# Reordering of the per-tile work on the Vector and Pool queues in the software-pipelined tokenizer/attention loop

A Trainium2 kernel in raw Bass, reviewed for correctness before it was run.

## The reference

~~~python
import numpy as np
import jax
import jax.numpy as jnp
def _softmax(x, axis=-1):
    return jax.nn.softmax(x, axis=axis)
def _gelu(x):
    return jax.nn.gelu(x, approximate=True)
def _silu(x):
    return jax.nn.silu(x)
def _sigmoid(x):
    return jax.nn.sigmoid(x)
def _layernorm(x, axis=-1, eps=1e-05):
    m = jnp.mean(x, axis=axis, keepdims=True)
    v = jnp.var(x, axis=axis, keepdims=True)
    return (x - m) / jnp.sqrt(v + eps)
def _scatter_add(tgt, idx, src, axis=0):
    return tgt.at[idx].add(src)
def _segment_sum(src, seg, n):
    return jax.ops.segment_sum(src, seg, n)
kernel_name = 'mk_vit_tower_d1_tok_img1024_r4_202159'
def setup_inputs(seed: int=0):
    np.random.seed(seed)
    _w = jnp.asarray
    def _rec_inputs():
        import jax
        import jax.numpy as jnp
        _rk = jax.random.key(seed)
        x = -0.00016672 + 0.999947 * jax.random.normal(jax.random.fold_in(_rk, 1), (64, 3, 96, 96), jnp.float32)
        return x
    x = _rec_inputs()
    def _L0_tok_setup():
        import jax, jax.numpy as jnp
        import numpy as np
        B, C, H, W = (64, 3, 96, 96)
        P = 16
        NP = H // P * (W // P)
        PD = C * P * P
        ED = 256
        NCLS = 1
        def _layernorm(x, g, b, eps=1e-05):
            mu = jnp.mean(x, axis=-1, keepdims=True)
            var = jnp.mean(jnp.square(x - mu), axis=-1, keepdims=True)
            return (x - mu) * jax.lax.rsqrt(var + eps) * g + b
        key = jax.random.key(seed)
        ks = jax.random.split(key, 8)
        x = jax.random.normal(ks[0], (B, C, H, W), dtype=jnp.float32)
        ln1_g = jnp.ones((PD,), jnp.float32)
        ln1_b = jnp.zeros((PD,), jnp.float32)
        W_proj = jax.random.normal(ks[1], (PD, ED), jnp.float32) / np.sqrt(PD)
        b_proj = jnp.zeros((ED,), jnp.float32)
        ln2_g = jnp.ones((ED,), jnp.float32)
        ln2_b = jnp.zeros((ED,), jnp.float32)
        cls_token = jax.random.normal(ks[2], (1, NCLS, ED), jnp.float32)
        pos_emb = jax.random.normal(ks[3], (1, NP + NCLS, ED), jnp.float32)
        return {'x': x, 'ln1_g': ln1_g, 'ln1_b': ln1_b, 'W_proj': W_proj, 'b_proj': b_proj, 'ln2_g': ln2_g, 'ln2_b': ln2_b, 'cls_token': cls_token, 'pos_emb': pos_emb}
    _L0_tok_all = _L0_tok_setup()
    _L0_tok_in = {k: v for k, v in _L0_tok_all.items() if k in ('ln1_g', 'ln1_b', 'W_proj', 'b_proj', 'ln2_g', 'ln2_b', 'cls_token', 'pos_emb')}
    del _L0_tok_all
    def _L0_attn_setup():
        import jax, jax.numpy as jnp
        import numpy as np
        B, L, H = (8, 512, 256)
        MASK_IDENTITY = True
        key = jax.random.key(seed)
        ks = jax.random.split(key, 7)
        s = 1.0 / np.sqrt(H)
        return {'x': jax.random.normal(ks[0], (B, L, H), dtype=jnp.float32), 'Wq': jax.random.uniform(ks[1], (H, H), jnp.float32, -s, s), 'bq': jax.random.uniform(ks[2], (H,), jnp.float32, -s, s), 'Wk': jax.random.uniform(ks[3], (H, H), jnp.float32, -s, s), 'bk': jax.random.uniform(ks[4], (H,), jnp.float32, -s, s), 'Wv': jax.random.uniform(ks[5], (H, H), jnp.float32, -s, s), 'bv': jax.random.uniform(ks[6], (H,), jnp.float32, -s, s)}
    _L0_attn_all = _L0_attn_setup()
    _L0_attn_in = {k: v for k, v in _L0_attn_all.items() if k in ('Wq', 'bq', 'Wk', 'bk', 'Wv', 'bv')}
    del _L0_attn_all
    def _L0_ffn_setup():
        import jax, jax.numpy as jnp
        from jax import lax
        import numpy as np
        B, S, D, H, DO, E, K = (4, 512, 256, 1024, 256, 8, 2)
        CAP_FACTOR = 1.5
        LN_EPS = 1e-05
        key = jax.random.key(seed)
        ks = jax.random.split(key, 8)
        s_in = 1.0 / np.sqrt(D)
        s_h = 1.0 / np.sqrt(H)
        return {'x': jax.random.normal(ks[0], (B, S, D), dtype=jnp.float32), 'router_w': jax.random.normal(ks[1], (D, E), dtype=jnp.float32) * s_in, 'router_b': jnp.zeros((E,), dtype=jnp.float32), 'w1': jax.random.normal(ks[2], (E, D, H), dtype=jnp.float32) * s_in, 'b1': jnp.zeros((E, H), dtype=jnp.float32), 'w2': jax.random.normal(ks[3], (E, H, DO), dtype=jnp.float32) * s_h, 'b2': jnp.zeros((E, DO), dtype=jnp.float32), 'ln_g': jnp.ones((DO,), dtype=jnp.float32), 'ln_b': jnp.zeros((DO,), dtype=jnp.float32)}
    _L0_ffn_all = _L0_ffn_setup()
    _L0_ffn_in = {k: v for k, v in _L0_ffn_all.items() if k in ('router_w', 'router_b', 'w1', 'b1', 'w2', 'b2', 'ln_g', 'ln_b')}
    del _L0_ffn_all
    return {'x': x, 'L0_tok_ln1_g': _L0_tok_in['ln1_g'], 'L0_tok_ln1_b': _L0_tok_in['ln1_b'], 'L0_tok_W_proj': _L0_tok_in['W_proj'], 'L0_tok_b_proj': _L0_tok_in['b_proj'], 'L0_tok_ln2_g': _L0_tok_in['ln2_g'], 'L0_tok_ln2_b': _L0_tok_in['ln2_b'], 'L0_tok_cls_token': _L0_tok_in['cls_token'], 'L0_tok_pos_emb': _L0_tok_in['pos_emb'], 'L0_attn_Wq': _L0_attn_in['Wq'], 'L0_attn_bq': _L0_attn_in['bq'], 'L0_attn_Wk': _L0_attn_in['Wk'], 'L0_attn_bk': _L0_attn_in['bk'], 'L0_attn_Wv': _L0_attn_in['Wv'], 'L0_attn_bv': _L0_attn_in['bv'], 'L0_ffn_router_w': _L0_ffn_in['router_w'], 'L0_ffn_router_b': _L0_ffn_in['router_b'], 'L0_ffn_w1': _L0_ffn_in['w1'], 'L0_ffn_b1': _L0_ffn_in['b1'], 'L0_ffn_w2': _L0_ffn_in['w2'], 'L0_ffn_b2': _L0_ffn_in['b2'], 'L0_ffn_ln_g': _L0_ffn_in['ln_g'], 'L0_ffn_ln_b': _L0_ffn_in['ln_b']}
def reference(x, L0_tok_ln1_g, L0_tok_ln1_b, L0_tok_W_proj, L0_tok_b_proj, L0_tok_ln2_g, L0_tok_ln2_b, L0_tok_cls_token, L0_tok_pos_emb, L0_attn_Wq, L0_attn_bq, L0_attn_Wk, L0_attn_bk, L0_attn_Wv, L0_attn_bv, L0_ffn_router_w, L0_ffn_router_b, L0_ffn_w1, L0_ffn_b1, L0_ffn_w2, L0_ffn_b2, L0_ffn_ln_g, L0_ffn_ln_b):
    import jax
    import jax.numpy as jnp
    def _L0_tok_ref(x, ln1_g, ln1_b, W_proj, b_proj, ln2_g, ln2_b, cls_token, pos_emb):
        import jax, jax.numpy as jnp
        import numpy as np
        B, C, H, W = (64, 3, 96, 96)
        P = 16
        NP = H // P * (W // P)
        PD = C * P * P
        ED = 256
        NCLS = 1
        def _layernorm(x, g, b, eps=1e-05):
            mu = jnp.mean(x, axis=-1, keepdims=True)
            var = jnp.mean(jnp.square(x - mu), axis=-1, keepdims=True)
            return (x - mu) * jax.lax.rsqrt(var + eps) * g + b
        b = x.shape[0]
        h, w = (H // P, W // P)
        patches = x.reshape(b, C, h, P, w, P)
        patches = patches.transpose(0, 2, 4, 3, 5, 1).reshape(b, h * w, P * P * C)
        z = _layernorm(patches, ln1_g, ln1_b)
        z = jnp.einsum('bnp,pe->bne', z, W_proj) + b_proj
        z = _layernorm(z, ln2_g, ln2_b)
        cls = jnp.broadcast_to(cls_token, (b, NCLS, ED))
        z = jnp.concatenate([cls, z], axis=1)
        z = z + pos_emb
        return z
    def _L0_attn_ref(x, Wq, bq, Wk, bk, Wv, bv):
        import jax, jax.numpy as jnp
        import numpy as np
        B, L, H = (8, 512, 256)
        MASK_IDENTITY = True
        q = jnp.einsum('blh,oh->blo', x, Wq) + bq
        k = jnp.einsum('blh,oh->blo', x, Wk) + bk
        v = jnp.einsum('blh,oh->blo', x, Wv) + bv
        hidden = q.shape[-1]
        attn = jnp.einsum('blh,bmh->blm', q / hidden, k)
        if MASK_IDENTITY:
            mask_value = -jnp.finfo(attn.dtype).max
            eye = jnp.eye(attn.shape[-1], dtype=bool)
            attn = jnp.where(eye[None, :, :], mask_value, attn)
        attn = jax.nn.softmax(attn, axis=-1)
        return jnp.einsum('blm,bmh->blh', attn, v)
    def _L0_ffn_ref(x, router_w, router_b, w1, b1, w2, b2, ln_g, ln_b):
        import jax, jax.numpy as jnp
        from jax import lax
        import numpy as np
        B, S, D, H, DO, E, K = (4, 512, 256, 1024, 256, 8, 2)
        CAP_FACTOR = 1.5
        LN_EPS = 1e-05
        Bx, Sx, Dx = x.shape
        N = Bx * Sx
        capacity = max(int(N * CAP_FACTOR / E), K)
        logits = jnp.einsum('bsd,de->bse', x, router_w) + router_b
        probs = jax.nn.softmax(logits, axis=-1)
        topv, topi = lax.top_k(probs, K)
        topv = topv / topv.sum(axis=-1, keepdims=True)
        flat_i = topi.reshape(-1)
        flat_v = topv.reshape(-1)
        mask = flat_i[None, :] == jnp.arange(E)[:, None]
        prio = jnp.where(mask, flat_v[None, :], -1.0)
        pv, pp = lax.top_k(prio, capacity)
        valid = pv > 0.0
        tok = jnp.where(valid, pp // K, 0)
        w = jnp.where(valid, pv, 0.0)
        x_flat = x.reshape(N, Dx)
        xin = x_flat[tok]
        h = jax.nn.gelu(jnp.einsum('ecd,edh->ech', xin, w1) + b1[:, None, :], approximate=False)
        out_e = jnp.einsum('ech,eho->eco', h, w2) + b2[:, None, :]
        out_e = out_e * w[..., None]
        out = jnp.zeros((N, DO), dtype=x.dtype)
        out = out.at[tok.reshape(-1)].add(out_e.reshape(-1, DO))
        out = out.reshape(Bx, Sx, DO)
        mu = out.mean(axis=-1, keepdims=True)
        var = out.var(axis=-1, keepdims=True)
        out = (out - mu) / jnp.sqrt(var + LN_EPS) * ln_g + ln_b
        return out
    h = _L0_tok_ref(x, L0_tok_ln1_g, L0_tok_ln1_b, L0_tok_W_proj, L0_tok_b_proj, L0_tok_ln2_g, L0_tok_ln2_b, L0_tok_cls_token, L0_tok_pos_emb)
    h = h + _L0_attn_ref(_layernorm(h, axis=-1), L0_attn_Wq, L0_attn_bq, L0_attn_Wk, L0_attn_bk, L0_attn_Wv, L0_attn_bv)
    h = h + _L0_ffn_ref(_layernorm(h, axis=-1), L0_ffn_router_w, L0_ffn_router_b, L0_ffn_w1, L0_ffn_b1, L0_ffn_w2, L0_ffn_b2, L0_ffn_ln_g, L0_ffn_ln_b)
    return h
_drawn_inputs = setup_inputs
def setup_inputs(seed=0):
    import zlib
    import numpy as np
    out = dict(_drawn_inputs(seed))
    spreads = {'L0_tok_ln1_g': (1.0, 0.2),
     'L0_tok_ln1_b': (0.0, 0.1),
     'L0_tok_b_proj': (0.0, 0.1),
     'L0_tok_ln2_g': (1.0, 0.2),
     'L0_tok_ln2_b': (0.0, 0.1),
     'L0_ffn_router_b': (0.0, 0.1),
     'L0_ffn_b1': (0.0, 0.1),
     'L0_ffn_b2': (0.0, 0.1),
     'L0_ffn_ln_g': (1.0, 0.2),
     'L0_ffn_ln_b': (0.0, 0.1)}
    factors = {'L0_attn_bq': 24.774, 'L0_attn_bk': 64.0}
    for name, (base, spread) in spreads.items():
        noise = np.random.default_rng([zlib.crc32(name.encode()), seed]).standard_normal(out[name].shape)
        drawn = base * np.exp(spread * noise) if base else spread * noise
        out[name] = jnp.asarray(drawn.astype(out[name].dtype))
    for name, factor in factors.items():
        out[name] = (out[name] * factor).astype(out[name].dtype)
    return out
~~~

## The kernel before

This version passed the check below.

Parts that the change does not touch are left out, as marked.

~~~python
from contextlib import ExitStack
import concourse.bass as bass
from concourse import mybir
fp32 = mybir.dt.float32
fp32r = mybir.dt.float32r
bf16 = mybir.dt.bfloat16
i32 = mybir.dt.int32
u32 = mybir.dt.uint32
u16 = mybir.dt.uint16
ALU = mybir.AluOpType
ACT = mybir.ActivationFunctionType
AX = mybir.AxisListType
EPS = 1e-5
MASKED = -3.0e38
def rep(ap, dim, n):
    shape = list(ap.shape)
    shape[dim] = n
    return ap.broadcast_to(shape)
def vit_tower(nc, x, ln1_g, ln1_b, w_proj, b_proj, ln2_g, ln2_b, cls_token, pos_emb,
              wq_t, bq, wk_t, bk, wv_t, bv, router_w, router_b, w1, b1, w2, b2, ln_g, ln_b, out):
    IMAGES, PATCHES, PD = x.shape
    ED = w_proj.shape[1]
    L = PATCHES + 1
    PER = 128 // L
    P = 112
    TILES = -(-IMAGES // PER)
    LIVE_LAST = (IMAGES - PER * (TILES - 1)) * L
    PC = PD // 128
    EC = ED // 128
    E, _, HID = w1.shape
    HC = HID // 128
    CAP = int(IMAGES * L * 1.5 / E)
    JT = -(-CAP // P)
    SLOTS = JT * P
    COLS = E * JT
    PAD = 24
    Q = 2 * TILES
    HALF = PD // 2
    TRASH = Q * P
    WAYS = 16
    SHIFTS = [12, 8, 4, 0]
    ctx = ExitStack()
    with ctx:
        def sb(name, shape, dt=fp32):
            return ctx.enter_context(nc.sbuf_tensor(name, shape, dt))
        def sem(name):
            return ctx.enter_context(nc.semaphore(name))
        x2_rows = nc.dram_tensor("x2_rows", [TILES * P, ED], fp32, kind="Internal").ap()
        y_rows = nc.dram_tensor("y_rows", [TRASH + COLS * P, ED], fp32, kind="Internal").ap()
# ... lines 50 to 89 left out
        ZT = 14
        FILLS = -(-Q // ZT)
        zero = scratch
        GATES = PAD * P
# ... lines 94 to 105 left out
        hstat = sb("hstat", [P, 6])
        hmv = sb("hmv", [P, 2])
        x1 = sb("x1", [P, 2, ED])
        x1T = sb("x1T", [128, 2, EC * P])
        qkT = sb("qkT", [128, 2 * EC, P])
# ... lines 111 to 115 left out
        psumr = sb("psumr", [P, 2])
        rinv = sb("rinv", [P, 1])
        probT = sb("probT", [P, P])
        gstat = sb("gstat", [P, 6])
        gmv = sb("gmv", [P, 2])
        x2 = sb("x2", [P, 2, ED])
        x2T = sb("x2T", [128, EC * P])
        rs = sb("rs", [P, 4, 3])
        H = sb("H", [P, TILES, ED])
        LG = sb("LG", [P, E, TILES])
# ... lines 126 to 137 left out
        V = sb("V", [P, E, PAD])
# ... lines 139 to 180 left out
        WS = EC * HID
# ... lines 182 to 200 left out
        pz = ctx.enter_context(nc.psum_tensor("pz", [128, 2, 512], fp32))
        pall = ctx.enter_context(nc.psum_tensor("pall", [128, 6, 512], fp32))
# ... lines 203 to 208 left out
        x_in = [sem("x_in0"), sem("x_in1")]
        x_st = sem("x_st"); x_mv = sem("x_mv"); x_rs0 = sem("x_rs0"); x_rs = sem("x_rs"); x_nb = sem("x_nb"); x_n = sem("x_n")
        xT_ps = sem("xT_ps"); xT_sb = sem("xT_sb"); z_ps = sem("z_ps"); xT_lo = sem("xT_lo"); wp_hi = sem("wp_hi"); c_zb = sem("c_zb")
        z_st = sem("z_st"); z_mv = sem("z_mv"); z_rs0 = sem("z_rs0"); z_rs = sem("z_rs"); z_n = sem("z_n")
        h_g = sem("h_g"); h_ok = sem("h_ok")
        h_st = sem("h_st"); h_mv = sem("h_mv"); h_rs0 = sem("h_rs0"); h_rs = sem("h_rs"); x1_ok = sem("x1_ok")
        x1T_ps = sem("x1T_ps"); x1T_sb = sem("x1T_sb"); qk_ps = sem("qk_ps"); v_ps = sem("v_ps")
        qk_sb = sem("qk_sb"); v_sb = sem("v_sb"); s_ps = sem("s_ps"); s_msk = sem("s_msk"); s_nmx = sem("s_nmx")
        p_ok = sem("p_ok"); pT_ps = sem("pT_ps"); pT_sb = sem("pT_sb"); o_ps = sem("o_ps")
        r_inv = sem("r_inv"); g_h = sem("g_h"); g_st = sem("g_st"); g_mv = sem("g_mv")
        g_rs0 = sem("g_rs0"); g_rs = sem("g_rs"); x2_ok = sem("x2_ok")
        x2_out = [sem("x2_out0"), sem("x2_out1")]
        x2T_ps = sem("x2T_ps"); x2T_sb = sem("x2T_sb"); l_ps = sem("l_ps"); l_sb = sem("l_sb")
# ... lines 222 to 244 left out
        turn = {}
        def plain(eng, *waits):
            for w, n in waits:
                need(eng, w, n)
# ... lines 249 to 252 left out
        N_W, N_G, N_A, N_L = 16 * 4, 16 * 4 * PER, 16 * 8, 16 * 4
        SKEW = 5
        STEPS = TILES + SKEW
# ... lines 256 to 265 left out
        def at(t):
            return t if isinstance(t, int) else bass.ds(t, 1)
        def tile_of(buf, t):
            if isinstance(t, int):
                return buf[:, t, :]
# ... lines 271 to 278 left out
        def _(sp):
# ... lines 280 to 299 left out
            def step(i, par):
                t = i + 2
                if live(t):
                    need(sp, x_n, i + 1)
                    load_x(t, par)
                t = i - 4
                if live(t):
                    need(sp, x2_ok, t + 1)
                    dram = x2_v[:, at(t), :]
                    if isinstance(t, int):
                        dram = x2_v[:, t:t + 1, :]
                    sp.dma_start(dram, x2[:, par:par + 1, :]).then_inc(x2_out[par], 16)
                if isinstance(i, int) and i == 1:
                    load(c_l, lng[:, :], rep(ln_g, 0, P))
                    load(c_l, lnb[:, :], rep(ln_b, 0, P))
                    load(c_l, b1t[:, :], b1)
                    load(c_l, b2b[:, :, :].rearrange("p a b -> p (a b)"), rep(b2, 0, P))
                if isinstance(i, int) and 0 <= i - 2 < FILLS:
                    if i == 2:
                        sp.wait_ge(s_xz, 2)
# ... lines 320 to 326 left out
            def load_w2(e):
                src = w2[e:e + 1] if isinstance(e, int) else w2[bass.ds(e, 1)]
                sp.dma_start(w2r[:, :, :], src.rearrange("a (k p) o -> p (a k) o", p=128)).then_inc(w2_in, 16)
            sp.wait_ge(x_n, TILES)
            sp.wait_ge(xT_ps, TILES)
            sp.wait_ge(z_ps, TILES)
# ... lines 333 to 343 left out
            PAIRS = TILES // 2
# ... lines 345 to 380 left out
        def _(act):
# ... lines 382 to 389 left out
            def norm_x(t, par):
                need(act, x_nb, t + 1)
                need(act, xT_ps, t - 1)
                nc.scalar.activation(xn[:, par, :], xin[:, par, :], ACT.Identity, bias=rs[:, 0, 2:3],
                                     scale=rs[:, 0, 1:2]).then_inc(x_n, 1)
            act.wait_ge(c_w, N_W)
            for c in range(PC):
# ... lines 397 to 407 left out
            def step(i, par):
                t = i - 3
                if live(t):
                    need(act, s_nmx, t + 1)
                    need(act, pT_ps, t)
                    need(act, r_inv, t - 1)
                    nc.scalar.activation(prob[:, :], masked[:, :], ACT.Exp, bias=nmax[:, 0:1], scale=1.0 / ED,
                                         accum_out=psumr[:, (par + 1) % 2:(par + 1) % 2 + 1]).then_inc(p_ok, 1)
                t = i
                if live(t):
                    need(act, xT_ps, t + 1)
                    need(act, z_ps, t)
                    nc.scalar.copy(xnTh.rearrange("p (b r) -> p b r", b=2), pz[:, :, 0:3 * P]).then_inc(xT_sb, 1)
                if isinstance(i, int) and i == 2:
                    act.wait_ge(c_a, N_A)
                t = i - 2
# ... lines 424 to 439 left out
                if live(t):
                    need(act, x1T_ps, t + 1)
                    need(act, v_ps, t - 1)
                    nc.scalar.copy(x1T[:, (par + 1) % 2, :], bank(6)[:, 0:EC * P]).then_inc(x1T_sb, 1)
# ... lines 444 to 492 left out
            def first_choice(q, par, k, first=False):
# ... lines 494 to 496 left out
                if not first:
                    act.wait_ge(c_ok, t - 1)
                nc.scalar.activation(ya[:, k, :], tile_of(yin, t * 2), ACT.Copy,
                                     scale=col(wtok[:, 0, :], t)).then_inc(a_ok, 1)
            def scaled(q, k, first=False):
# ... lines 502 to 527 left out
        def _(pe):
# ... lines 529 to 535 left out
            def step(i, par):
                odd = (par + 1) % 2
                t = i
                if live(t):
                    need(pe, x_n, t + 1)
                    need(pe, xT_lo, t)
                    for c in range(PC):
                        m = nc.tensor.transpose(bank(c // 3)[:, (c % 3) * P:(c % 3 + 1) * P],
                                                xn[:, par, c * 128:(c + 1) * 128], ident[0:P, 0:P])
                    m.then_inc(xT_ps, 1)
                if isinstance(i, int) and i == 2:
                    pe.wait_ge(c_a, N_A)
                t = i - 2
# ... lines 549 to 570 left out
                if live(t):
                    need(pe, x2T_sb, t + 1)
                    need(pe, l_sb, t)
                    need(pe, g_h, t + 2 if not isinstance(t, int) else min(t + 2, TILES))
                    for c in range(EC):
                        m = nc.tensor.matmul(bank(7)[0:P, 0:E], x2T[:, c * P:(c + 1) * P], rw[:, c, :],
                                             start=(c == 0), stop=(c == EC - 1))
                    m.then_inc(l_ps, 1)
                t = i
                if isinstance(i, int) and i == 0:
                    pe.wait_ge(c_dve, 2)
                if live(t):
# ... lines 583 to 591 left out
                if live(t):
                    need(pe, pT_sb, t + 1)
                    need(pe, v_sb, t + 1)
                    need(pe, l_sb, t - 1)
                    need(pe, g_h, t)
                    nc.tensor.matmul(bank(7)[0:P, 0:ED], probT[:, :], v[:, odd, :], start=True, stop=True)\
                        .then_inc(o_ps, 1)
                t = i - 2
# ... lines 600 to 607 left out
                if live(t):
                    need(pe, x1_ok, t + 1)
                    need(pe, x1T_sb, t)
                    for c in range(EC):
                        m = nc.tensor.transpose(bank(6)[:, c * P:(c + 1) * P],
                                                x1[:, odd, c * 128:(c + 1) * 128], ident[0:P, 0:P])
                    m.then_inc(x1T_ps, 1)
                t = i - 4
                if live(t):
                    need(pe, x2_ok, t + 1)
                    if not isinstance(t, int) or t + 3 <= TILES:
                        need(pe, v_sb, t + 3)
# ... lines 620 to 624 left out
            pe.wait_ge(l_sb, TILES)
            pe.wait_ge(g_h, TILES)
            pe.wait_ge(x2T_sb, TILES)
            pe.wait_ge(c_pool, 4)
# ... lines 629 to 694 left out
            expert(E - 1, 1, last=True)
        @block.vector
        def _(dve):
            V_ = nc.vector
            V_.memset(xin[:, :, :], 0.0).then_inc(s_xz, 1)
            V_.memset(g2m[:, :], 0.0)
            V_.memset(posb[:, :], 0.0)
            V_.memset(posadd[:, :], 0.0).then_inc(s_zero, 1)
            V_.memset(V[:, :, :], 0.0)
            dve.wait_ge(c_w, N_W)
            dve.wait_ge(c_pool, 1)
            V_.tensor_copy(ln1bb[:, :, :], rep(ln1b[:, :].rearrange("p (c a) -> p c a", a=1), 2, 2)).then_inc(c_dve, 1)
            def stats_x(t, par):
                need(dve, x_mv, t)
                three = 48
                if isinstance(t, int):
                    n = sum(min(PER, IMAGES - PER * s) for s in range(par, t + 1, 2))
                    dve.wait_ge(x_in[par], 16 * n)
                else:
                    dve.wait_ge(x_in[par], (t - par + 2) * (three // 2))
                for hlf in range(2):
                    m = V_.bn_stats(xstat[:, hlf, :], xin[:, par, hlf * HALF:(hlf + 1) * HALF])
                m.then_inc(x_st, 1)
                plain(dve, (x_st, t + 1), (x_nb, t))
                V_.bn_aggr(xmv[:, :], xstat[:, :, :].rearrange("p a b -> p (a b)")).then_inc(x_mv, 1)
            stats_x(0, 0)
            dve.wait_ge(wp_hi, 1)
            for c in range(PC):
                V_.scalar_tensor_tensor(wpl[:, c, :], wproj[:, c, :], ln1g[:, c:c + 1], wph[:, c, :].bitcast(fp32),
                                        ALU.mult, ALU.subtract)
            dve.wait_ge(c_pe, 1)
            V_.tensor_copy(zb[:, :], bank(2)[0:2, 0:ED]).then_inc(c_zb, 1)
            dve.wait_ge(c_zb, 1)
            V_.tensor_copy(zbh[:, :], zb[:, :]).then_inc(c_zb, 1)
            dve.wait_ge(c_zb, 2)
            V_.tensor_tensor(zb[:, :], zb[:, :], zbh[:, :].bitcast(fp32), ALU.subtract).then_inc(c_zb, 1)
            V_.tensor_scalar(zbm[:, :], zbh[:, :].bitcast(fp32), ident[0:2, 0:1], None, ALU.mult).then_inc(c_zb, 1)
            dve.wait_ge(c_zb, 4)
            V_.scalar_tensor_tensor(zbias[:, :], zb[:, :], ident[0:2, 1:2], zbm[:, :], ALU.mult, ALU.add)\
                .then_inc(c_dve, 1)
            def step(i, par):
                odd = (par + 1) % 2
                masked_t, z_t, g_t, h_t = i - 3, i - 1, i - 4, i - 1
                if live(masked_t):
                    t = masked_t
                    if isinstance(t, int) and t == 0:
                        dve.wait_ge(c_pool, 2)
                    plain(dve, (s_ps, t + 1), (p_ok, t), (s_nmx, t))
                    V_.tensor_tensor_reduce(masked[:, :], bank(5)[0:P, 0:P], amask[:, :], 1.0, MASKED,
                                            ALU.add, ALU.max, smax[:, 0:1]).then_inc(s_msk, 1)
                if live(g_t):
                    need(dve, o_ps, g_t + 1)
                    need(dve, g_h, g_t)
                    V_.reciprocal(rinv[:, :], psumr[:, par:par + 1]).then_inc(r_inv, 1)
                if live(masked_t):
                    need(dve, s_msk, masked_t + 1)
                    V_.tensor_scalar(nmax[:, :], smax[:, :], -1.0 / ED, None, ALU.mult).then_inc(s_nmx, 1)
                if live(z_t):
                    t = z_t
                    need(dve, z_rs, t + 1)
                    need(dve, h_g, t)
                    V_.tensor_scalar(zn[:, :], bank(2)[0:P, 0:ED], zmv[:, 0:1], rs[:, 1, 1:2],
                                     ALU.subtract, ALU.mult).then_inc(z_n, 1)
                if live(g_t):
                    t = g_t
                    need(dve, r_inv, t + 1)
                    V_.scalar_tensor_tensor(tile_of(H, t), bank(7)[0:P, 0:ED], rinv[:, 0:1], tile_of(H, t),
                                            ALU.mult, ALU.add).then_inc(g_h, 1)
                t = i
                if live(t):
                    need(dve, xT_sb, t + 1)
                    V_.tensor_tensor(xnTl.rearrange("p (b r) -> p b r", b=2), pz[:, :, 0:3 * P],
                                     xnTh.bitcast(fp32).rearrange("p (b r) -> p b r", b=2),
                                     ALU.subtract).then_inc(xT_lo, 1)
                if live(g_t):
                    t = g_t
                    plain(dve, (g_h, t + 1), (g_mv, t))
                    V_.bn_stats(gstat[:, :], tile_of(H, t)).then_inc(g_st, 1)
                t = i - 2
                if live(t):
                    if isinstance(t, int) and t == 0:
                        dve.wait_ge(c_a, N_A)
                    need(dve, v_ps, t + 1)
                    need(dve, o_ps, t - 1)
                    V_.tensor_tensor(v[:, par, :], bank(4)[0:P, 0:ED], bvb[:, :], ALU.add).then_inc(v_sb, 1)
                if live(g_t):
                    t = g_t
                    plain(dve, (g_st, t + 1), (x2_ok, t))
                    V_.bn_aggr(gmv[:, :], gstat[:, :]).then_inc(g_mv, 1)
                if live(h_t):
                    t = h_t
                    plain(dve, (h_ok, t + 1))
                    V_.bn_stats(hstat[:, :], tile_of(H, t)).then_inc(h_st, 1)
                t = i - 5
                if live(t):
                    need(dve, l_ps, t + 1)
                    V_.tensor_tensor(LG[:, :, at(t)] if not isinstance(t, int) else LG[:, :, t:t + 1],
                                     bank(7)[0:P, 0:E].rearrange("p (e a) -> p e a", a=1),
                                     rbb[:, :].rearrange("p (e a) -> p e a", a=1), ALU.add).then_inc(l_sb, 1)
                if live(h_t):
                    t = h_t
                    plain(dve, (h_st, t + 1), (x1_ok, t))
                    V_.bn_aggr(hmv[:, :], hstat[:, :]).then_inc(h_mv, 1)
                if isinstance(i, int) and i == 0:
                    stats_x(1, 1)
                t = i + 2
                if live(t):
                    stats_x(t, par)
                t = i - 1
                if live(t):
                    need(dve, h_rs, t + 1)
                    need(dve, x1T_ps, t - 1)
                    V_.tensor_scalar(x1[:, odd, :], tile_of(H, t), hmv[:, 0:1], rs[:, 2, 1:2],
                                     ALU.subtract, ALU.mult).then_inc(x1_ok, 1)
                t = i - 4
                if live(t):
                    need(dve, g_rs, t + 1)
                    need(dve, x2T_ps, t - 1)
                    if isinstance(t, int):
                        need(dve, x2_out[par], 16 * (t // 2))
                    else:
                        need(dve, x2_out[par], (t - par) * 8)
                    V_.tensor_scalar(x2[:, par, :], tile_of(H, t), gmv[:, 0:1], rs[:, 3, 1:2],
                                     ALU.subtract, ALU.mult).then_inc(x2_ok, 1)
                if isinstance(i, int) and i == 0:
                    dve.wait_ge(c_g, N_G)
                    V_.tensor_tensor(posb[:, :], posb[:, :], posadd[:, :], ALU.add).then_inc(c_dve, 1)
                if isinstance(i, int) and i == 1:
                    V_.memset(zero[:, :], 0.0).then_inc(s_xz, 1)
                if isinstance(i, int) and i == 6:
                    dve.wait_ge(c_pool, 4)
                    V_.tensor_scalar(thi[:, 0:1], pidx[:, :], WAYS - 1, None, ALU.bitwise_and).then_inc(c_zb, 1)
                    dve.wait_ge(c_zb, 5)
                    V_.tensor_copy(way[:, :], thi[:, 0:1]).then_inc(c_zb, 1)
                    dve.wait_ge(c_zb, 6)
                    for k, sh in enumerate(SHIFTS):
                        unit, nxt = 2.0 ** sh, 2.0 ** SHIFTS[k + 1] if k + 1 < len(SHIFTS) else 0.0
                        V_.tensor_scalar(nextd[:, k:k + 1], way[:, :], nxt - unit, -unit, ALU.mult, ALU.add)
                t = i
                if live(t):
                    need(dve, z_ps, t + 1)
                    need(dve, z_n, t)
                    V_.bn_stats(zstat[:, :], bank(2)[0:P, 0:ED]).then_inc(z_st, 1)
                t = i
                if live(t):
                    plain(dve, (z_st, t + 1))
                    V_.bn_aggr(zmv[:, :], zstat[:, :]).then_inc(z_mv, 1)
            pipeline(dve, step, 7, 19)
            seq = 0
            def link(inst):
                nonlocal seq
                seq += 1
                inst.then_inc(d_seq, 1)
                dve.wait_ge(d_seq, seq)
            def over_e(a):
                return a.rearrange("p e t -> p t e")
            def per_tile(a):
                return rep(a.rearrange("p (a t) -> p a t", a=1), 1, E)
            dve.wait_ge(l_sb, TILES)
            scores = LG
            for k, oh in enumerate((oh1, oh2)):
                link(V_.tensor_reduce(m12[:, k, :], over_e(scores[:, :, :]), AX.X, ALU.max))
                link(V_.tensor_tensor(eqm[:, :, :], scores[:, :, :], per_tile(m12[:, k, :]), ALU.is_equal))
                link(V_.tensor_tensor(eqm[:, :, :], eqm[:, :, :], erev[:, :, :], ALU.mult))
                link(V_.tensor_reduce(f12[:, k, :], over_e(eqm[:, :, :]), AX.X, ALU.max))
                link(V_.tensor_tensor(oh[:, :, :], eqm[:, :, :], per_tile(f12[:, k, :]), ALU.is_equal))
                if k == 0:
                    link(V_.scalar_tensor_tensor(lg2[:, :, :].rearrange("p e t -> p (e t)"),
                                                 oh1[:, :, :].rearrange("p e t -> p (e t)"), MASKED,
                                                 LG[:, :, :].rearrange("p e t -> p (e t)"), ALU.mult, ALU.add))
                    scores = lg2
            V_.tensor_tensor(dl[:, :], m12[:, 1, :], m12[:, 0, :], ALU.subtract).then_inc(r_dl, 1)
            dve.wait_ge(r_ed, 1)
            link(V_.tensor_scalar(dl[:, :], ed[:, :], 1.0, None, ALU.add))
            link(V_.reciprocal(gate[:, 0, :], dl[:, :]))
            link(V_.tensor_tensor(gate[:, 0, :], gate[:, 0, :], valid[:, :], ALU.mult))
            link(V_.tensor_tensor(gate[:, 1, :], gate[:, 0, :], ed[:, :], ALU.mult))
            V_.tensor_tensor(V[:, :, 0:TILES], oh1[:, :, :], per_tile(gate[:, 0, :]), ALU.mult)
            link(V_.tensor_tensor(V2[:, :, :], oh2[:, :, :], per_tile(gate[:, 1, :]), ALU.mult))
            link(V_.tensor_tensor(V[:, :, 0:TILES], V[:, :, 0:TILES], V2[:, :, :], ALU.add))
            dve.wait_ge(s_fill, 16 * FILLS)
            for k in range(2):
# ... lines 877 to 920 left out
            posf = pos[:, :, :, :].rearrange("p s e t -> p (s e t)")
            link(V_.tensor_tensor(posf, tincl[:, :, :].rearrange("p a t -> p (a t)"), bank(3)[0:P, 0:n], ALU.subtract))
            link(V_.tensor_tensor(posf, posf, bank(2)[0:P, 0:n], ALU.add))
            above = rep(tincl[:, 0:E, TILES - 1:TILES], 2, TILES)
# ... lines 925 to 939 left out
            BIG = 1.5 * 2.0 ** 23
# ... lines 941 to 958 left out
            link(V_.scalar_tensor_tensor(drow[:, :], bank(4)[0:P, 0:COLS], float(Q), kch[:, :], ALU.mult, ALU.add))
            link(V_.tensor_scalar(idf[:, :], drow[:, :], float(Q), 0.0, ALU.subtract, ALU.max))
            link(V_.tensor_copy(gidx[:, :], idf[:, :]))
            V_.tensor_scalar(gidx[:, :], gidx[:, :], 1, None, ALU.logical_shift_right).then_inc(r_idx, 1)
            link(V_.scalar_tensor_tensor(drow[:, :], drow[:, :], -float(Q), empty[:, :], ALU.add, ALU.add))
            V_.tensor_copy(didx[:, :], drow[:, :]).then_inc(r_idx, 1)
            def h_split(e, k):
# ... lines 966 to 968 left out
                dve.wait_ge(h_hi, u + 1)
                V_.tensor_tensor(hl[:, k, :], hr[:, k % 2, :], hh[:, k, :].bitcast(fp32), ALU.subtract)\
                    .then_inc(h_lo, 1)
            def x_low(e):
                dve.wait_ge(x_hi, e + 1)
                V_.tensor_tensor(xgl[:, :, :], pall[:, 2:4, 0:SLOTS], xgh[:, :, :].bitcast(fp32), ALU.subtract)\
                    .then_inc(x_lo, 1)
            def w1_low(e):
                dve.wait_ge(w1_hi, e + 1)
                V_.tensor_tensor(w1l[:, :, :], w1r[:, :, :], w1h[:, :, :].bitcast(fp32), ALU.subtract)\
                    .then_inc(w1_lo, 1)
            def take_y(e, par, first, last):
                if not first:
                    dve.wait_ge(y_out[par], e_count(e, par, 16 * JT) - 16 * JT)
                for j in range(JT):
                    if j == 1 and not last:
                        w1_low(e + 1)
                    dve.wait_ge(y_ps, e * JT + j + 1)
# ... lines 987 to 1004 left out
            def summed(q, par, first=False):
                for k in range(2):
                    t = q * 2 + k
                    dve.wait_ge(a_ok, t + 1)
                    if not first:
                        dve.wait_ge(c_d, t - 1)
                    V_.scalar_tensor_tensor(yc[:, k, :], tile_of(yin, t * 2 + 1), col(wtok[:, 1, :], t), ya[:, k, :],
                                            ALU.mult, ALU.add).then_inc(c_ok, 1)
                for k in range(2):
# ... lines 1014 to 1016 left out
                for k in range(2):
                    t = q * 2 + k
                    plain(dve, (c_st, t + 1)) if first else plain(dve, (c_st, t + 1), (c_rs0, q))
                    V_.bn_aggr(ymv[:, k, :], ystat[:, k, :]).then_inc(c_mv, 1)
                for k in range(2):
                    t = q * 2 + k
# ... lines 1023 to 1025 left out
                    V_.scalar_tensor_tensor(yd[:, k, :], yc[:, k, :], ymv[:, k, 0:1], lng[:, :],
                                            ALU.subtract, ALU.mult).then_inc(c_d, 1)
            summed(0, 0, True)
            with dve.Fori(0, (TILES // 2 - 1) // 2) as j:
# ... lines 1030 to 1032 left out
        def _(pool):
            G = nc.gpsimd
# ... lines 1035 to 1052 left out
                                     pattern=[[0, L]], channel_multiplier=1))
                link(G.affine_select(out=blk, in_=blk, compare_op=ALU.is_ge, fill=MASKED, base=hi_ - 1,
                                     pattern=[[0, L]], channel_multiplier=-1))
            G.affine_select(out=amask[:, :], in_=amask[:, :], compare_op=ALU.not_equal, fill=MASKED, base=0,
                            pattern=[[-1, P]], channel_multiplier=1).then_inc(c_pool, 1)
            pool.wait_ge(c_pool, 2)
            def rstd(slot, mv, ready, n, mid, done):
                plain(pool, (ready, n))
                G.tensor_scalar(rs[:, slot, 0:1], mv[:, 1:2], EPS, None, ALU.add).then_inc(mid, 1)
                need(pool, mid, n)
                G.tensor_tensor(rs[:, slot, 1:2], rs[:, slot, 0:1], neghalf[:, :], ALU.pow).then_inc(done, 1)
            def scale_x(t):
                rstd(0, xmv, x_mv, t + 1, x_rs0, x_rs)
                plain(pool, (x_rs, t + 1))
                G.tensor_scalar(rs[:, 0, 2:3], xmv[:, 0:1], rs[:, 0, 1:2], -1.0, ALU.mult, ALU.mult).then_inc(x_nb, 1)
            scale_x(0)
            def masks_table():
                G.memset(onesf[:, :], 1.0)
                link(G.memset(onesb[:, :], 1.0))
                G.affine_select(out=below[:, :], in_=onesb[:, :], compare_op=ALU.is_gt, fill=0.0, base=0,
                                pattern=[[1, 128]], channel_multiplier=-1)
                g3 = grp[:, :].rearrange("p (e w) -> p e w", w=WAYS)
                link(G.affine_select(out=g3, in_=onesb[:, :].rearrange("p (e w) -> p e w", w=WAYS), compare_op=ALU.is_ge,
                                     fill=0.0, base=0, pattern=[[-WAYS, E], [0, WAYS]], channel_multiplier=1))
                link(G.affine_select(out=g3, in_=g3, compare_op=ALU.is_ge, fill=0.0, base=WAYS - 1,
                                     pattern=[[WAYS, E], [0, WAYS]], channel_multiplier=-1))
                G.affine_select(out=pick[:, :], in_=onesf[:, 0:E], compare_op=ALU.is_equal, fill=0.0, base=0,
                                pattern=[[-WAYS, E]], channel_multiplier=1).then_inc(c_pool, 1)
            def live_table():
                link(G.memset(valid[:, :], 1.0))
                G.affine_select(out=valid[:, TILES - 1:TILES], in_=valid[:, TILES - 1:TILES], compare_op=ALU.is_gt,
                                fill=0.0, base=LIVE_LAST, pattern=[[0, 1]], channel_multiplier=-1)
                G.affine_select(out=valid[:, 0:TILES - 1], in_=valid[:, 0:TILES - 1], compare_op=ALU.is_gt,
                                fill=0.0, base=PER * L, pattern=[[0, TILES - 1]], channel_multiplier=-1)
                G.memset(keep0[:, :, :], 1.0)
                link(G.memset(row1[:, :], 0.0))
                G.memset(keep0[:, :, 0:1], 0.0)
            def index_table():
                f = dict(allow_small_or_imprecise_dtypes=True)
                G.iota(erev[:, :, :], [[-1, E], [0, TILES]], base=E, channel_multiplier=0, **f)
                G.iota(base1[:, :, :], [[SLOTS, E], [0, TILES]], base=1, channel_multiplier=0, **f)
                G.iota(iorow[:, :], [[1, P]], base=0, channel_multiplier=0, **f)
                G.iota(iorowb[:, :], [[1, P]], base=0, channel_multiplier=0, **f)
                G.iota(qidx[:, :], [[1, 2], [2, TILES]], base=0, channel_multiplier=0, **f)
                G.iota(trash[:, :], [[P, COLS]], base=TRASH + Q, channel_multiplier=1, **f)
                G.iota(row1[:, :], [[0, 1]], base=1, channel_multiplier=1, **f)
                G.iota(pidx[:, :], [[0, 1]], base=0, channel_multiplier=1).then_inc(c_pool, 1)
            def step(i, par):
                t = i - 1
                if live(t):
                    need(pool, z_n, t + 1)
                    if isinstance(t, int) and t == 0:
                        pool.wait_ge(c_g, N_G)
                        pool.wait_ge(c_dve, 3)
                    G.tensor_tensor(tile_of(H, t), zn[:, :], g2m[:, :], ALU.mult).then_inc(h_g, 1)
                    plain(pool, (h_g, t + 1))
                    G.tensor_tensor(tile_of(H, t), tile_of(H, t), posb[:, :], ALU.add).then_inc(h_ok, 1)
                t = i - 4
                if live(t):
                    need(pool, x2_ok, t)
                    rstd(3, gmv, g_mv, t + 1, g_rs0, g_rs)
                t = i - 1
                if live(t):
                    need(pool, x1_ok, t)
                    rstd(2, hmv, h_mv, t + 1, h_rs0, h_rs)
                if isinstance(i, int) and i == 0:
                    pool.wait_ge(x_n, 1)
                    scale_x(1)
                t = i + 2
                if live(t):
                    need(pool, x_n, t)
                    scale_x(t)
                if isinstance(i, int) and 2 <= i < 5:
                    (masks_table, live_table, index_table)[i - 2]()
                t = i
                if live(t):
                    rstd(1, zmv, z_mv, t + 1, z_rs0, z_rs)
            pipeline(pool, step, 7, 19)
            pool.wait_ge(x2_ok, TILES)
            pool.wait_ge(c_l, N_L)
            with pool.Fori(0, TILES) as t:
                G.tensor_tensor(tile_of(H, t), tile_of(H, t), lnb[:, :], ALU.add).then_inc(hb, 1)
            pool.wait_ge(r_hi, 1)
            G.tensor_tensor(ohval[:, :, 1, :], ohhi[:, :, :], rep(qidx[:, :].rearrange("p (q a) -> p q a", a=1), 2, COLS),
                            ALU.mult).then_inc(r_val, 1)
            pool.wait_ge(r_idx, 1)
            for par in range(2):
                pool.wait_ge(x2_out[par], 16 * (TILES // 2))
            pool.wait_ge(s_fill, 16 * FILLS)
            def icol(buf, e):
                return buf[:, e * JT:(e + 1) * JT] if isinstance(e, int) else buf[:, bass.ds(e * JT, JT)]
            def gather(e, par):
                need(pool, gT_ps, e - 1)
                G.tensor_copy(gst[:, par, :], icol(gidx, e)).then_inc(i_st, 1)
                plain(pool, (i_st, e + 1))
                for j in range(JT):
                    pool.indirect_dma_start(
                        xg[:, par, j, :], None, x2_rows,
                        bass.IndirectOffsetOnAxis(ap=gst[:, par, j:j + 1], axis=0)).then_inc(g_in[par][j], 16)
            def w2_low(e):
                for half in range(2):
                    pool.wait_ge(w2_hi, e * 2 + half + 1)
                    k = half * HC // 2
                    G.tensor_tensor(w2l[:, k:k + HC // 2, :], w2r[:, k:k + HC // 2, :],
                                    w2h[:, k:k + HC // 2, :].bitcast(fp32), ALU.subtract).then_inc(w2_lo, 1)
            def scatter(e, par):
                for j in range(JT):
                    plain(pool, (y_sb, e * JT + j + 1))
                    if j == 0:
                        G.tensor_copy(dst[:, par, :], icol(didx, e)).then_inc(i_dst, 1)
                        plain(pool, (i_dst, e + 1))
                    pool.indirect_dma_start(
                        y_rows, bass.IndirectOffsetOnAxis(ap=dst[:, par, j:j + 1], axis=0),
                        y[:, par, j, :], None).then_inc(y_out[par], 16)
            def serve(e, par, more=True):
                w2_low(e)
                if more:
                    gather(e + 2, par)
                scatter(e, par)
            gather(0, 0)
            gather(1, 1)
            w2_low(0)
            pool.wait_ge(r_idx, 2)
            gather(2, 0)
            scatter(0, 0)
            serve(1, 1)
            with pool.Fori(0, (E - 4) // 2) as j:
                for par in range(2):
                    serve(j * 2 + 2 + par, par)
# ... lines 1182 to 1184 left out
            def finish(q, par, first=False):
                if first:
                    plain(pool, (c_mv, q * 2 + 2))
                else:
                    plain(pool, (c_mv, q * 2 + 2), (u_ok, q * 2))
                G.tensor_scalar(yrs[:, 0, :], ymv[:, :, 1], EPS, None, ALU.add).then_inc(c_rs0, 1)
                pool.wait_ge(c_rs0, q + 1)
                G.tensor_tensor(yrs[:, 1, :], yrs[:, 0, :], rep(neghalf[:, :], 1, 2), ALU.pow).then_inc(c_rs, 1)
                if not (isinstance(q, int) and q < 2):
                    pool.wait_ge(o_out[par], 32 * (q // 2) if isinstance(q, int) else (q - par) * 16)
                for k in range(2):
                    t = q * 2 + k
                    plain(pool, (u_ok, t + 1))
                    G.tensor_tensor(yo[:, 2 * par + k, :], yu[:, k, :], tile_of(H, t), ALU.add).then_inc(o_ok, 1)
            finish(0, 0, True)
            finish(1, 1)
# ... lines 1201 to 1204 left out
def kernel(**inputs):
# ... lines 1206 to 1209 left out
    B, C, S, _ = a["x"].shape
    ED = a["L0_tok_W_proj"].shape[1]
    n = round((a["L0_tok_pos_emb"].shape[1] - 1) ** 0.5)
    p = S // n
    E, D, HID = a["L0_ffn_w1"].shape
# ... lines 1215 to 1231 left out
    ins = [nc.dram_tensor(k, v_.shape, mybir.dt.from_np(v_.dtype), kind="ExternalInput").ap()
           for k, v_ in arrays.items()]
    out = nc.dram_tensor("out", (B * (n * n + 1), ED), fp32, kind="ExternalOutput").ap()
# ... lines 1235 to 1238 left out
~~~

## The change

The change shortens the critical chain of the pipelined tower loop by issuing work in a better order inside each trip. On the Vector queue the attention residual update of H goes ahead of the `zn` normalisation. The input statistics for tile `i + 2` move up to fill the gap between `bn_stats` and `bn_aggr` of the second layernorm, and `x2` is produced before `x1`. On the Pool queue the input scale for tile `i + 2` is computed before the two `rstd` calls for `gmv` and `hmv`, to match the new Vector order. The arithmetic itself is meant to stay the same.

~~~diff
--- before.py
+++ after.py
@@ -748,19 +748,19 @@
                     V_.reciprocal(rinv[:, :], psumr[:, par:par + 1]).then_inc(r_inv, 1)
                 if live(masked_t):
                     need(dve, s_msk, masked_t + 1)
                     V_.tensor_scalar(nmax[:, :], smax[:, :], -1.0 / ED, None, ALU.mult).then_inc(s_nmx, 1)
+                if live(g_t):
+                    t = g_t
+                    need(dve, r_inv, t + 1)
+                    V_.scalar_tensor_tensor(tile_of(H, t), bank(7)[0:P, 0:ED], rinv[:, 0:1], tile_of(H, t),
+                                            ALU.mult, ALU.add).then_inc(g_h, 1)
                 if live(z_t):
                     t = z_t
                     need(dve, z_rs, t + 1)
                     need(dve, h_g, t)
                     V_.tensor_scalar(zn[:, :], bank(2)[0:P, 0:ED], zmv[:, 0:1], rs[:, 1, 1:2],
                                      ALU.subtract, ALU.mult).then_inc(z_n, 1)
-                if live(g_t):
-                    t = g_t
-                    need(dve, r_inv, t + 1)
-                    V_.scalar_tensor_tensor(tile_of(H, t), bank(7)[0:P, 0:ED], rinv[:, 0:1], tile_of(H, t),
-                                            ALU.mult, ALU.add).then_inc(g_h, 1)
                 t = i
                 if live(t):
                     need(dve, xT_sb, t + 1)
                     V_.tensor_tensor(xnTl.rearrange("p (b r) -> p b r", b=2), pz[:, :, 0:3 * P],
@@ -769,19 +769,22 @@
                 if live(g_t):
                     t = g_t
                     plain(dve, (g_h, t + 1), (g_mv, t))
                     V_.bn_stats(gstat[:, :], tile_of(H, t)).then_inc(g_st, 1)
+                t = i + 2
+                if live(t):
+                    stats_x(t, par)
+                if live(g_t):
+                    t = g_t
+                    plain(dve, (g_st, t + 1), (x2_ok, t))
+                    V_.bn_aggr(gmv[:, :], gstat[:, :]).then_inc(g_mv, 1)
                 t = i - 2
                 if live(t):
                     if isinstance(t, int) and t == 0:
                         dve.wait_ge(c_a, N_A)
                     need(dve, v_ps, t + 1)
                     need(dve, o_ps, t - 1)
                     V_.tensor_tensor(v[:, par, :], bank(4)[0:P, 0:ED], bvb[:, :], ALU.add).then_inc(v_sb, 1)
-                if live(g_t):
-                    t = g_t
-                    plain(dve, (g_st, t + 1), (x2_ok, t))
-                    V_.bn_aggr(gmv[:, :], gstat[:, :]).then_inc(g_mv, 1)
                 if live(h_t):
                     t = h_t
                     plain(dve, (h_ok, t + 1))
                     V_.bn_stats(hstat[:, :], tile_of(H, t)).then_inc(h_st, 1)
@@ -794,19 +797,8 @@
                 if live(h_t):
                     t = h_t
                     plain(dve, (h_st, t + 1), (x1_ok, t))
                     V_.bn_aggr(hmv[:, :], hstat[:, :]).then_inc(h_mv, 1)
-                if isinstance(i, int) and i == 0:
-                    stats_x(1, 1)
-                t = i + 2
-                if live(t):
-                    stats_x(t, par)
-                t = i - 1
-                if live(t):
-                    need(dve, h_rs, t + 1)
-                    need(dve, x1T_ps, t - 1)
-                    V_.tensor_scalar(x1[:, odd, :], tile_of(H, t), hmv[:, 0:1], rs[:, 2, 1:2],
-                                     ALU.subtract, ALU.mult).then_inc(x1_ok, 1)
                 t = i - 4
                 if live(t):
                     need(dve, g_rs, t + 1)
                     need(dve, x2T_ps, t - 1)
@@ -815,8 +807,14 @@
                     else:
                         need(dve, x2_out[par], (t - par) * 8)
                     V_.tensor_scalar(x2[:, par, :], tile_of(H, t), gmv[:, 0:1], rs[:, 3, 1:2],
                                      ALU.subtract, ALU.mult).then_inc(x2_ok, 1)
+                t = i - 1
+                if live(t):
+                    need(dve, h_rs, t + 1)
+                    need(dve, x1T_ps, t - 1)
+                    V_.tensor_scalar(x1[:, odd, :], tile_of(H, t), hmv[:, 0:1], rs[:, 2, 1:2],
+                                     ALU.subtract, ALU.mult).then_inc(x1_ok, 1)
                 if isinstance(i, int) and i == 0:
                     dve.wait_ge(c_g, N_G)
                     V_.tensor_tensor(posb[:, :], posb[:, :], posadd[:, :], ALU.add).then_inc(c_dve, 1)
                 if isinstance(i, int) and i == 1:
@@ -1106,23 +1104,23 @@
                         pool.wait_ge(c_dve, 3)
                     G.tensor_tensor(tile_of(H, t), zn[:, :], g2m[:, :], ALU.mult).then_inc(h_g, 1)
                     plain(pool, (h_g, t + 1))
                     G.tensor_tensor(tile_of(H, t), tile_of(H, t), posb[:, :], ALU.add).then_inc(h_ok, 1)
-                t = i - 4
-                if live(t):
-                    need(pool, x2_ok, t)
-                    rstd(3, gmv, g_mv, t + 1, g_rs0, g_rs)
-                t = i - 1
-                if live(t):
-                    need(pool, x1_ok, t)
-                    rstd(2, hmv, h_mv, t + 1, h_rs0, h_rs)
                 if isinstance(i, int) and i == 0:
                     pool.wait_ge(x_n, 1)
                     scale_x(1)
                 t = i + 2
                 if live(t):
                     need(pool, x_n, t)
                     scale_x(t)
+                t = i - 4
+                if live(t):
+                    need(pool, x2_ok, t)
+                    rstd(3, gmv, g_mv, t + 1, g_rs0, g_rs)
+                t = i - 1
+                if live(t):
+                    need(pool, x1_ok, t)
+                    rstd(2, hmv, h_mv, t + 1, h_rs0, h_rs)
                 if isinstance(i, int) and 2 <= i < 5:
                     (masks_table, live_table, index_table)[i - 2]()
                 t = i
                 if live(t):
~~~

## The check

The check is the build for the chip, then a run in the instruction-level simulator with its race detector on. The run must end, and the outputs must be finite and agree with the reference within bounds. The ways it can end:

A. it passes
B. a data race: two accesses to the same memory (SBUF, PSUM or DRAM) that nothing orders, a PSUM bank conflict among them
C. a semaphore race: a wait that different increments can meet, or an increment or clear that is not ordered with a wait and can change what the wait sees
D. deadlock or hang: instructions wait on each other for ever, whether the build finds the cycle, the simulator stops, or the run times out
E. NaN or inf turns up in an output or on the way
F. wrong values: finite, but they differ from the reference by more than the check allows
G. a read of memory that was never written or still holds another tile's data, or an access out of bounds
H. the build refuses the kernel: no space, an operand or instruction that the hardware rules do not allow, or a check of the builder such as low-precision accumulation
I. the chip stops the program with an error

## The review, before the run

**Input statistics: `xstat`, `xmv`, `x_st`, `x_mv`, `x_nb` (highest risk).** Before the change, `stats_x` had three call sites: `stats_x(0, 0)` before the pipeline, `stats_x(1, 1)` under `isinstance(i, int) and i == 0`, and `stats_x(t, par)` for `t = i + 2`. The diff removes the last two and re-adds only `t = i + 2`. With `i` starting at 0 the calls now cover tiles 0, 2, 3, 4 and so on, so tile 1 has none. No unchanged line supplies it: the earlier version passed with exactly one call for each tile.

Counts on the Vector queue in trip 0:
- After `stats_x(0, 0)`, `x_st` = 1 and `x_mv` = 1. Pool's `scale_x(0)` brings `x_nb` to 1.
- In trip 0 only `xT_lo` runs ahead of the new site. It needs `xT_sb` >= 1, which ACT and PE can supply from tile 0.
- `stats_x(2, 0)` then begins with `need(dve, x_mv, t)`, that is `x_mv` >= 2. Only `bn_aggr` in `stats_x`, on this same queue, increments `x_mv`, so the value stays at 1.
- If that wait were elided as a same-engine wait, `plain(dve, (x_st, t + 1), (x_nb, t))` would ask for `x_st` >= 3 when only 2 are possible. It would also ask for `x_nb` >= 2, which needs Pool's `scale_x(1)`.

The other queues in trip 0:
- Pool still runs `pool.wait_ge(x_n, 1)` and then `scale_x(1)`, whose `plain(pool, (ready, n))` is `x_mv` >= 2. It blocks as well.
- ACT's `norm_x(1)` needs `x_nb` >= 2, and PE's trip 1 needs `x_n` >= 2.
- SP's `load_x(3)` needs `x_n` >= 2.

All five queues end up waiting on the missing tile. Over the whole loop `x_mv` can receive only TILES - 1 increments, while `scale_x` of the last tile wants TILES.

**Pool order.** `scale_x(i + 2)` now stands ahead of `rstd(2, ...)` and needs `x_n` >= i + 2. If ACT's `norm_x(i + 1)` follows its `x1T` copy in a trip, that copy needs `x1_ok` of tile i - 1, which needs the `h_rs` Pool has not yet issued. ACT's position for it is in lines left out. This is a second, unproven way to stall.

**H update moved ahead of `zn`.** It writes tile i - 4 of H, and Pool's `h_g` writes tile i - 1, so the tiles are disjoint. `need(dve, r_inv, t + 1)` still stands before it, and the `o_ps` wait still precedes the reciprocal. Bank 7 reuse is still gated by `g_h`. Safe.

**`zn`.** It still waits for `z_rs` and `h_g`. The next `bn_stats` of bank 2 still waits for `z_n`-ordered work. Safe.

**`gmv`/`gstat`.** `bn_aggr` keeps `(g_st, t + 1), (x2_ok, t)`, and a `stats_x` placed between does not touch those buffers. Safe.

**`x2` before `x1`.** They use different buffers, slots 3 and 2 of `rs`, and separate semaphores. Pool issues `rstd(3)` before `rstd(2)`, in the same order. Safe.

**`xin` reuse.** The load of tile i + 2 waits for `x_n` >= i + 1, and `stats_x` waits on `x_in[par]` with unchanged counts. Moving it earlier adds no race.

**Shapes, dtypes, numerics.** No operand changes, so the builder has nothing new to refuse. Wrong values would need the kernel to run past trip 0.

The place that deserves least trust is the start of the pipeline, where tile 1's statistics used to be issued.

A 2%, B 1%, C 1%, D 94%, E 0%, F 1%, G 0%, H 1%, I 0%.

Forecast: D.

## The result

The version deadlocked.

~~~text
DeadlockException: Deadlock detected!
simulate(): machine quiescent with 9 timeline(s) still parked — deadlock:
  core 0 I-2830: parked on SemWait { wait: SyncWait { sync_type: semaphore, id: 113, ant_name: Some("x_mv"), wait_mode: sem_ge_imm, wait_value: Some(2), wait_reg: None }, receive_overhead_ns: 11 }
  core 0 I-363: parked on SemWait { wait: SyncWait { sync_type: semaphore, id: 116, ant_name: Some("x_nb"), wait_mode: sem_ge_imm, wait_value: Some(2), wait_reg: None }, receive_overhead_ns: 8 }
  core 0 I-365: parked on DeviceAcquire { device: Engine { engine: Activation, component: WAIT_STAGE }, role: OTHER, parts: DeviceParts { mask: 65535, mode: 0 } }
  core 0 I-4314: parked on SemWait { wait: SyncWait { sync_type: semaphore, id: 113, ant_name: Some("x_mv"), wait_mode: sem_ge_imm, wait_value: Some(2), wait_reg: None }, receive_overhead_ns: 35 }
  core 0 I-4316: parked on DeviceAcquire { device: Engine { engine: Pool, component: WAIT_STAGE }, role: OTHER, parts: DeviceParts { mask: 65535, mode: 0 } }
  core 0 I-4318: parked on DeviceAcquire { device: Engine { engine: Pool, component: WAIT_STAGE }, role: OTHER, parts: DeviceParts { mask: 65535, mode: 0 } }
  core 0 I-4320: parked on DeviceAcquire { device: Engine { engine: Pool, component: WAIT_STAGE }, role: OTHER, parts: DeviceParts { mask: 65535, mode: 0 } }
  core 0 I-77: parked on SemWait { wait: SyncWait { sync_type: semaphore, id: 117, ant_name: Some("x_n"), wait_mode: sem_ge_imm, wait_value: Some(2), wait_reg: None }, receive_overhead_ns: 0 }
  core 0 I-994: parked on SemWait { wait: SyncWait { sync_type: semaphore, id: 117, ant_name: Some("x_n"), wait_mode: sem_ge_imm, wait_value: Some(2), wait_reg: None }, receive_overhead_ns: 12 }
  Core 0: DVE waits for an instruction of its own.
  The program has branches, so an instruction said to be still to come may never run.
  Core 0: DVE is stuck at I-2830 (EventSemaphore, just before kernel.py:716): x_mv (Sem113) is 1 and must be >= 2. DVE I-2835 (BNStatsAggregate, kernel.py:719) would add 1, but comes 4 instructions after this wait, on the same engine; 9 more instructions would add to it.
  Core 0: PE is stuck at I-994 (EventSemaphore, just before kernel.py:543): x_n (Sem117) is 1 and must be >= 2. ACT I-363 (Activation, kernel.py:393) would add 1, but ACT is stuck at it; 8 more instructions would add to it.
[cut]
~~~

## The repair

A later version passed the same check. Against the failing version:

~~~diff
--- before.py
+++ after.py
@@ -764,18 +764,20 @@
                 if live(t):
                     need(dve, xT_sb, t + 1)
                     V_.tensor_tensor(xnTl.rearrange("p (b r) -> p b r", b=2), pz[:, :, 0:3 * P],
                                      xnTh.bitcast(fp32).rearrange("p (b r) -> p b r", b=2),
                                      ALU.subtract).then_inc(xT_lo, 1)
                 if live(g_t):
                     t = g_t
                     plain(dve, (g_h, t + 1), (g_mv, t))
                     V_.bn_stats(gstat[:, :], tile_of(H, t)).then_inc(g_st, 1)
+                if isinstance(i, int) and i == 0:
+                    stats_x(1, 1)
                 t = i + 2
                 if live(t):
                     stats_x(t, par)
                 if live(g_t):
                     t = g_t
                     plain(dve, (g_st, t + 1), (x2_ok, t))
                     V_.bn_aggr(gmv[:, :], gstat[:, :]).then_inc(g_mv, 1)
                 t = i - 2
                 if live(t):
~~~

## Why

**The fault.** The change removed these two lines from the Vector queue and put them back nowhere:

`if isinstance(i, int) and i == 0:`
`stats_x(1, 1)`

The block next to them, `t = i + 2` with `stats_x(t, par)`, was only moved up. With `stats_x(0, 0)` ahead of the pipeline, the calls now cover tiles 0, 2, 3 and so on. Tile 1 has none.

**How the message comes about.**
- `stats_x(0, 0)` ends in `bn_aggr(...).then_inc(x_mv, 1)`, so `x_mv` is 1.
- In trip 0 the blocks for `i - 1` to `i - 5` are not live. The Vector queue issues the `xnTl` subtraction and then reaches `stats_x(2, 0)`.
- That call opens with `need(dve, x_mv, t)`, which is `x_mv` >= 2. Nothing before it can supply the second increment. The next `bn_aggr` on `xmv` is the one inside the same call, behind the wait.

The tool says this directly: "x_mv (Sem113) is 1 and must be >= 2", and "DVE waits for an instruction of its own". The vector queue is therefore its own waiter and holder.

**The other queues follow from it.**
- Pool in trip 0 passes `pool.wait_ge(x_n, 1)` and enters `scale_x(1)`, whose `plain(pool, (ready, n))` is also `x_mv` >= 2 (I-4314). Its increment of `x_nb` lies behind that wait.
- ACT at I-363 stands in `norm_x(1)`, since `need(act, x_nb, t + 1)` asks for 2. It waits for Pool.
- PE at I-994 needs `x_n` >= 2, which by `need(pe, x_n, t + 1)` is trip 1. The tool names ACT's I-363 as the increment it lacks.
- I-77 also wants `x_n` >= 2. That fits SP's `need(sp, x_n, i + 1)` in trip 1, though the printed text does not name its engine.

**A count that agrees.** `TILES` is 22 (64 images, 3 to a tile). If `pipeline(dve, step, 7, 19)` unrolls trips 0 to 6, loops over trips 7 to 18 with two trips in its body, and unrolls the rest, the `i + 2` block is emitted 7 + 2 + 1 = 10 times. The tool lists I-2835 and "9 more instructions". The body of `pipeline` is left out above, so this is a check on the reading, not a proof.

**The repair.** It restores `stats_x(1, 1)` under `i == 0`, directly ahead of the `t = i + 2` block at that block's new place. The restored call needs only `x_mv` >= 1, `x_nb` >= 1 (from `scale_x(0)`), its own `bn_stats`, and tile 1's load. It raises `x_mv` to 2. That releases both `stats_x(2, 0)` and Pool's `scale_x(1)`, and so ACT and PE after them. This is a cure: tile 1's mean and variance were never computed in the failing version, so relaxing waits instead could not have supplied them. Without the `x_mv` wait alone, the same call would still have stopped at `(x_st, t + 1)`, which asks for 3 when only 2 can come (not run).

**What has nothing to do with it.** The repaired version keeps every other move, among them the H update before `zn`, `stats_x` before the `gmv` aggregation, `x2` before `x1`, and Pool's `scale_x` before the two `rstd` calls. It passes, so none of them causes a stall there.

**Not settled.** Nothing shown says whether the reordering gains time, or why the two lines went missing.

## On a chip

It would hang on a chip too, as the code has it: the second increment of `x_mv` sits behind the wait that needs it on the same queue, so no timing can release it. The Trainium skill's page "Debugging Trainium Hangs" lists unsatisfiable semaphore waits among the usual causes of a kernel hang, which ends in an execution timeout; no chip run is shown.

## The review in hindsight

The review was right, in letter and in cause. The deciding step was listing the call sites of `stats_x` before and after the diff: three before, and two removed with only `t = i + 2` re-added, so that the calls "cover tiles 0, 2, 3, 4 and so on". It then checked the count at the exact wait, `need(dve, x_mv, t)` with t = 2 against an `x_mv` of 1, which is the wait the tool reports. The places it predicted for Pool, ACT and PE match the parked instructions, and its SP prediction fits I-77.

Its second suspicion, that Pool's `scale_x(i + 2)` ahead of `rstd(2, ...)` might stall through ACT, was marked unproven and depends on ACT lines left out above. The repaired version keeps that Pool order and passes, so the suspicion did not hold there.

## What to carry to other kernels

When a change moves blocks inside a software-pipelined step, pair every removed line with an added one and treat any line left over as a suspect. First-trip special cases such as `if isinstance(i, int) and i == 0:` deserve the first look, because a general block may not reach the tile they serve: here `t = i + 2` never reaches tile 1. Then count each semaphore's increments, tile by tile, up to each wait on it: a wait whose value can be reached only with an increment that stands behind that wait on the same queue can never be met.
